# A change to a kernel

A Trainium2 kernel in raw Bass. Each change is traced through the code before it is run; then its result is given, and at the end why.

## The inputs

From the reference program:

~~~python
kernel_name = 'mk_prb_d2_jaxref_r8_b1c2cc'
~~~

The reference program's inputs, by name, type and shape:

~~~text
L0_attn_x: float32 [8, 256, 256]
L0_attn_W: float32 [256, 256]
L0_attn_lam_logit: float32 [4]
L0_attn_eta: float32 [4]
L0_attn_gamma: float32 [256]
L0_attn_beta: float32 [256]
L0_ffn_Wg: float32 [8, 256, 256]
L0_ffn_Wu: float32 [8, 256, 256]
L0_ffn_Wd: float32 [8, 256, 256]
L0_ffn_Ga: float32 [2, 256, 64]
L0_ffn_Gb: float32 [2, 64, 256]
L0_ffn_Ua: float32 [2, 256, 64]
L0_ffn_Ub: float32 [2, 64, 256]
L0_ffn_Da: float32 [2, 256, 64]
L0_ffn_Db: float32 [2, 64, 256]
L0_ffn_Wr: float32 [256, 8]
L0_ffn_temperature: float32 [1]
L1_attn_Wr: float32 [256, 256]
L1_attn_Wk: float32 [256, 256]
L1_attn_Wv: float32 [256, 256]
L1_attn_Wo: float32 [256, 256]
L1_attn_decay: float32 [256]
L1_attn_gn_weight: float32 [256]
L1_attn_gn_bias: float32 [256]
L1_ffn_gate_w: float32 [8, 256]
L1_ffn_expert_w: float32 [8, 256, 256]
L1_ffn_expert_b: float32 [8, 256]
~~~

## The kernel

This version passes the check below. Parts that the changes do not touch are left out, as marked.

~~~python
import math
from contextlib import ExitStack
import numpy as np
import concourse.bass as bass
from concourse import mybir
from concourse.alu_op_type import AluOpType as ALU
F32 = mybir.dt.float32
F32R = mybir.dt.float32r
I32 = mybir.dt.int32
U32 = mybir.dt.uint32
ACT = mybir.ActivationFunctionType
AX = mybir.AxisListType
P = 128
BATCH, TIME, D = 8, 256, 256
E = 8
RANK = 64
LORA = 6
KC = D // P
GB = 2
# ... lines 20 to 26 stand in the diff
BIAS_ROWS = (0, 32, 64)
BIAS_K = 96
LN_EPS = 1e-5
GN_EPS = 1e-5
CENTER = 1.0 / math.e
LOWER = 0.5 - math.log(4.0 / 3.0)
LOWER_LOGIT = math.log(LOWER / (1.0 - LOWER))
ORDER = (2, 3, 4, 5, 6, 7, 0, 1)
# ... lines 35 to 41 stand in the diff
MATS = len(NAMES)
WHOLE = slice(0, TILES)
HALVES = (slice(0, TILES // 2), slice(TILES // 2, TILES))
LORA_NAMES = ("gate0", "up0", "gate1", "up1", "down0", "down1")
# ... lines 46 to 56 left out
        self.eng, self.sem, self.count = eng, sem, 0
# ... lines 58 to 61 left out
def build(nc, x, weights, lora_gu, lora_down, small, bias, gamma_row, beta_row, out):
    ctx = ExitStack()
    with ctx:
        def sb(name, shape, dt=F32):
            return ctx.enter_context(nc.sbuf_tensor(name, shape, dt))
        def sem(name):
            return ctx.enter_context(nc.semaphore(name))
        w_hi = sb("w_hi", [P, MATS, KC, D], F32R)
        w_lo_at = nc.sbuf_base
        w_lo = sb("w_lo", [P, MATS, KC, D], F32R)
        w_raw = nc.alloc_sbuf_tensor_at("w_raw", [P, MATS, KC * D], F32, offset=w_lo_at)
        routers = sb("routers", [P, 2, KC, 2, E], F32R)
        toep_hi = sb("toep_hi", [P, TIME], F32R)
        toep_lo = sb("toep_lo", [P, TIME], F32R)
        gamma = sb("gamma", [P, D])
        beta = sb("beta", [P, D])
        carry_gain = sb("carry_gain", [P, KC, TIME])
# ... lines 79 to 87 left out
        bias_w = sb("bias_w", [BIAS_K, D], F32R)
        bias_raw = sb("bias_raw", [P, D])
        mean_w = bias_raw[:, 0:P]
        xres = sb("xres", [P, TILES, D])
        ln = sb("ln", [P, TILES, D])
        xT_hi = sb("xT_hi", [P, KC, GT], F32R)
        xT_lo = sb("xT_lo", [P, KC, GT], F32R)
        y_at = nc.sbuf_base
        sb("y_area", [P, 2, KC, GT])
        yT_hi = nc.alloc_sbuf_tensor_at("yT_hi", [P, KC, GT], F32R, offset=y_at)
        yT_lo = nc.alloc_sbuf_tensor_at("yT_lo", [P, KC, GT], F32R, offset=y_at + KC * GT * 4)
        gu_factors = nc.alloc_sbuf_tensor_at("gu_factors", [P, 4, D], F32, offset=y_at)
        down_factors = nc.alloc_sbuf_tensor_at("down_factors", [RANK, 4, D], F32, offset=y_at + 4 * D * 4)
        scan_part = nc.alloc_sbuf_tensor_at("scan_part", [P, TILES, D], F32, offset=y_at)
        z_hi = yT_hi[:, :, :].rearrange("p k (b d) -> p k b d", b=GB)
        z_lo = yT_lo[:, :, :].rearrange("p k (b d) -> p k b d", b=GB)
        mid_at = nc.sbuf_base
        mid = sb("mid", [P, KC, GT])
        mid_hi = sb("mid_hi", [P, 2, KC, GT], F32R)
        mid_lo = sb("mid_lo", [P, 2, KC, GT], F32R)
        acc = sb("acc", [P, TILES, D])
# ... lines 109 to 120 left out
        stats1 = sb("stats1", [P, TILES, 6])
# ... lines 122 to 144 left out
        weight0 = sb("weight0", [P, TILES, E])
# ... lines 146 to 151 left out
        G0, U0, G1, U1, D0, D1, M0, M1 = [
            ctx.enter_context(nc.psum_tensor(n, [P, 512], F32))
            for n in ("G0", "U0", "G1", "U1", "D0", "D1", "M0", "M1")]
        GU = [G0, U0, G1, U1]
        DN = [D0, D1]
        MT = [M0, M1]
# ... lines 158 to 203 left out
        scan_added = sem("scan_added")
# ... lines 205 to 207 left out
        silu_ready = sem("silu_ready")
        mid_ready = sem("mid_ready")
        mid_hi_ready = sem("mid_hi_ready")
        mid_lo_ready = sem("mid_lo_ready")
        down_ps = sem("down_ps")
        down_added = sem("down_added")
# ... lines 214 to 217 left out
        logit1_ps = sem("logit1_ps")
# ... lines 219 to 231 left out
        att_hi_ready = sem("att_hi_ready")
        att_lo_ready = sem("att_lo_ready")
        y_ps = sem("y_ps")
# ... lines 235 to 240 stand in the diff
            return tile[:, WHERE[name], k, cols]
        def load_x(eng, g, half):
# ... lines 243 to 248 stand in the diff
        @block.sync
        def _(sp):
            def load_chunk(c):
                first, end = CHUNKS[c]
                sp.dma_start(w_raw[:, first:end, :], weights[:, first:end, :]).then_inc(chunk_loaded[c], 16)
            def load_gu(e):
                rows = slice(e * RANK, (e + 1) * RANK)
# ... lines 256 to 281 left out
        def _(pool):
# ... lines 283 to 290 left out
            nc.gpsimd.affine_select(out=carry_gain[:, 0, :], in_=carry_gain[:, 0, :],
                                    compare_op=ALU.not_equal, fill=1.0, base=0, pattern=[[-1, TIME]],
                                    channel_multiplier=1).then_inc(const_made, 1)
            def add_beta(g):
                pool.wait_ge(xn_ready, at(g, 2, 2))
                pool.wait_ge(xn_act_ready, at(g, 2, 2))
                for t in range(TILES):
                    last = nc.gpsimd.tensor_tensor(xres[:, t, :], xres[:, t, :], beta[:, :], ALU.add)
                last.then_inc(beta_added, 1)
            def split_low(first, end):
                for n in range(first, end):
                    pool.wait_ge(high_ready, n + 1)
                    flat = w_lo[:, n, :, :].rearrange("p k d -> p (k d)")
                    nc.gpsimd.tensor_tensor(flat, w_raw[:, n, :],
                                            w_hi[:, n, :, :].rearrange("p k d -> p (k d)").bitcast(F32),
# ... lines 306 to 311 left out
            pool.wait_ge(mid_ready, at(0, 2 * E, 2 * 1 + 2))
# ... lines 313 to 315 left out
            pool.wait_ge(mid_ready, at(0, 2 * E, 2 * 4 + 1))
# ... lines 317 to 327 left out
            def scan_add(g):
                pool.wait_ge(gamma_loaded, 16)
                for t in range(TILES):
# ... lines 331 to 337 stand in the diff
                        .then_inc(scan_added, 1)
            def att_low(g):
                for c in range(KC):
                    pool.wait_ge(att_hi_ready, at(g, KC, c + 1))
# ... lines 342 to 350 stand in the diff
                    pool.wait_ge(gain_ready, 1)
                    split_low(34, 36)
                    add_beta(1)
# ... lines 354 to 356 left out
        def _(pe):
# ... lines 358 to 363 left out
            def passes(out_ap, pairs, first=True, last=True):
                n = 0
                for a_hi, a_lo, b_hi, b_lo in pairs:
                    for a, b in ((a_hi, b_hi), (a_hi, b_lo), (a_lo, b_hi)):
                        ins = nc.tensor.matmul(out_ap, a, b, start=(first and n == 0),
                                               stop=(last and n == 3 * len(pairs) - 1))
                        n += 1
                return ins
            def lora(i):
                src, row = LORA_FACTORS[i]
                a, b = src[row:row + RANK, 2 * (i % 2), :], src[row:row + RANK, 2 * (i % 2) + 1, :]
                for k in range(KC):
                    ins = nc.tensor.matmul(LORA_PS[i][:, k * D:(k + 1) * D], a[:, k * P:(k + 1) * P], b,
                                           start=True, stop=True)
                ins.then_inc(lora_ps, 1)
            def transpose_x(g):
                for k in range(KC):
                    for t in range(TILES):
                        if k == 0:
                            if t < 2:
                                pe.wait_ge(xn_ready, at(g, 2, t + 1))
                            else:
                                pe.wait_ge(xn_act_ready, at(g, 2, t - 1))
# ... lines 387 to 400 stand in the diff
                    for half in range(2):
                        cols = slice((2 * b + half) * P, (2 * b + half + 1) * P)
                        ins = passes(MT[b][:, half * D:(half + 1) * D],
                                     [(xT_hi[:, k, cols], xT_lo[:, k, cols], w_at(w_hi, "mix", k),
                                       w_at(w_lo, "mix", k)) for k in range(KC)])
                    ins.then_inc(z_ps, 1)
            def scan(g):
                pe.wait_ge(z_lo_ready, at(g, GB, GB))
                now = (toep_hi[:, 0:P], toep_lo[:, 0:P])
                before = (toep_hi[:, P:TIME], toep_lo[:, P:TIME])
                passes(M0[:, :], [(*now, yT_hi[:, 0, :], yT_lo[:, 0, :])]).then_inc(h_ps, 1)
                passes(M1[:, :], [(*before, yT_hi[:, 0, :], yT_lo[:, 0, :]),
                                  (*now, yT_hi[:, 1, :], yT_lo[:, 1, :])]).then_inc(h_ps, 1)
            def first_gate_up():
                for up in range(2):
                    n = WHERE[NAMES[up]]
                    cols = slice(0, P)
                    for k in range(KC):
                        pe.wait_ge(high_ready, n + 1)
                        pe.wait_ge(xT_hi_ready, k + 1)
                        nc.tensor.matmul(GU[up][:, :], w_hi[:, n, k, cols], xT_hi[:, k, :], start=k == 0, stop=False)
                    for k in range(KC):
                        pe.wait_ge(vector_low_ready, n + 1)
                        nc.tensor.matmul(GU[up][:, :], w_lo[:, n, k, cols], xT_hi[:, k, :], start=False, stop=False)
                    for k in range(KC):
                        pe.wait_ge(xT_lo_ready, k + 1)
                        ins = nc.tensor.matmul(GU[up][:, :], w_hi[:, n, k, cols], xT_lo[:, k, :], start=False,
                                               stop=k == KC - 1)
                    ins.then_inc(gu_ps, 1)
            def gate_up(g, e, chunks=range(KC)):
                for q in [2 * c + up for c in chunks for up in range(2)]:
                    c, up = q // 2, q % 2
                    if e:
                        pe.wait_ge(mid_ready if up else silu_ready, at(g, 2 * E, 2 * (e - 1) + c + 1))
                    name = f"{'up' if up else 'gate'}{ORDER[e]}"
                    if c == 0:
                        need(name)
                    passes(GU[q][:, :], [(w_at(w_hi, name, k, slice(c * P, (c + 1) * P)),
                                          w_at(w_lo, name, k, slice(c * P, (c + 1) * P)),
                                          xT_hi[:, k, :], xT_lo[:, k, :]) for k in range(KC)])\
                        .then_inc(gu_ps, 1)
            def down(g, e):
                need(f"down{ORDER[e]}")
                pe.wait_ge(mid_lo_ready, at(g, 2 * E, 2 * e + 2))
                for t in range(TILES):
                    if t % 2 == 0 and e:
                        pe.wait_ge(down_added, at(g, 2 * E, 2 * (e - 1) + t // 2 + 1))
                    cols = slice(t * P, (t + 1) * P)
                    ins = passes(DN[t // 2][:, (t % 2) * D:(t % 2 + 1) * D],
                                 [(mid_hi[:, e % 2, k, cols], mid_lo[:, e % 2, k, cols],
# ... lines 451 to 456 stand in the diff
                    for k in range(KC):
                        ins = nc.tensor.transpose(MT[k][:, t * P:(t + 1) * P], ln[:, t, k * P:(k + 1) * P],
# ... lines 459 to 467 stand in the diff
                    if c == 0:
                        need(name)
                    passes(bank[:, cols], [(w_at(w_hi, name, k, slice(c * P, (c + 1) * P)),
                                            w_at(w_lo, name, k, slice(c * P, (c + 1) * P)),
                                            yT_hi[:, k, cols], yT_lo[:, k, cols]) for k in range(KC)])\
                        .then_inc(rkv_ps, 1)
            def expert_pair(g, job):
# ... lines 475 to 478 left out
                bank = (GU + MT)[job % 6]
# ... lines 480 to 485 left out
                cols = slice(t * P, (t + 1) * P)
                first = WHERE[f"expert{2 * pair}"]
                passes(bank[:, :].rearrange("p (e d) -> p e d", e=2),
                       [(yT_hi[:, k, cols], yT_lo[:, k, cols],
                         w_hi[:, first:first + 2, k, :], w_lo[:, first:first + 2, k, :]) for k in range(KC)])\
# ... lines 491 to 502 left out
            def project_o(g):
# ... lines 504 to 507 left out
                for t in range(TILES):
                    cols = slice(t * P, (t + 1) * P)
                    o = DN[t // 2][:, (t % 2) * D:(t % 2 + 1) * D]
                    nc.tensor.matmul(o, gatesT[:, cols], bias_w[:, :], start=True, stop=False)
                    ins = passes(o, [(att_hi[:, k, cols], att_lo[:, k, cols], w_at(w_hi, "o", k),
                                      w_at(w_lo, "o", k)) for k in range(KC)], first=False)
# ... lines 514 to 516 left out
            for _ in range(WARMUPS):
                nc.tensor.matmul(D1[:, :], xT_lo[:, 0, 0:P], xT_lo[:, 0, :], start=True, stop=True)
            pe.wait_ge(const_made, 5)
            transpose_x(0)
            first_gate_up()
            gate_up(0, 0, [1])
# ... lines 523 to 531 stand in the diff
                        pe.wait_ge(lora_gu_loaded[0], 16)
                        for i in (0, 1):
                            lora(i)
                    if g == 0 and e == 3:
# ... lines 536 to 541 left out
                        pe.wait_ge(lora_down_loaded, 16)
                        for i in (4, 5):
                            lora(i)
                    if e == 1:
# ... lines 546 to 561 stand in the diff
                    router(D0, 0, xT_hi, xT_lo, logit0_ps)
                    transpose_y(g)
                    gate_up(nxt, 0, [1])
                    logits(g)
                    pe.wait_ge(silu_ready, at(nxt, 2 * E, 2))
                    pe.wait_ge(mid_ready, at(nxt, 2 * E, 2))
                    pe.wait_ge(logit0_ready, at(nxt, 1, 1))
                    pe.wait_ge(down_added, at(g, 2 * E, 2 * E))
# ... lines 570 to 586 stand in the diff
                        transpose_gates(g)
                    if job == 5:
                        moments(g, 0)
# ... lines 590 to 597 left out
        def _(act):
            def copy(o, i):
                return nc.scalar.activation(o, i, ACT.Copy)
# ... lines 601 to 603 left out
            def high(n):
# ... lines 605 to 608 left out
                copy(w_hi[:, n, :, :].rearrange("p k d -> p (k d)"), w_raw[:, n, :]).then_inc(high_ready, 1)
            def x_high(g):
                for k in range(KC):
                    act.wait_ge(xT_ps, at(g, KC, k + 1))
                    copy(xT_hi[:, k, :], MT[k][:, :]).then_inc(xT_hi_ready, 1)
            def z_high(g):
                for b in range(GB):
                    act.wait_ge(z_ps, at(g, GB, b + 1))
                    copy(z_hi[:, :, b, :], halves_of(MT[b])).then_inc(z_hi_ready, 1)
            def silu(g, e, c, mid_used=True):
                act.wait_ge(gu_ps, at(g, 4 * E, 4 * e + 2 * c + 1))
                if mid_used:
                    act.wait_ge(mid_lo_ready, at(g, 2 * E, 2 * (e - 1) + c + 1 if e else 0))
                nc.scalar.activation(mid[:, c, :], GU[2 * c][:, :], ACT.Silu).then_inc(silu_ready, 1)
# ... lines 623 to 628 stand in the diff
            def route_exp(g):
                act.wait_ge(route_dve, at(g, 1, 1))
                nc.scalar.activation(th_e[:, 0, :, :], dist[:, :, :], ACT.Tanh, scale=-1.0 / (2 * 0.1))\
# ... lines 632 to 634 left out
            def scan_norm(g):
                act.wait_ge(scan_stats_ready, at(g, 1, 1))
                for t in range(TILES):
                    nc.scalar.activation(scan_part[:, t, :], MT[t % 2][:, (t // 2) * D:(t // 2 + 1) * D],
# ... lines 639 to 646 left out
            nc.scalar.activation(shift0[:, 0:1], temp, ACT.Silu).then_inc(table_loaded, 1)
# ... lines 648 to 655 left out
            silu(0, 0, 0, mid_used=False)
            high(4)
            silu(0, 0, 1, mid_used=False)
# ... lines 659 to 665 left out
            silu(0, 1, 1)
            for c in range(KC):
                mid_high(0, 1, c)
# ... lines 669 to 684 stand in the diff
                            high(n)
                    if e == 2 and nxt is not None:
# ... lines 687 to 692 stand in the diff
                for part, tiles in enumerate([WHOLE] if nxt is not None else HALVES):
                    cols = slice(tiles.start * P, tiles.stop * P)
                    for k in range(KC):
                        act.wait_ge(yT_ps, at(g, KC, KC * part + k + 1))
                        copy(yT_hi[:, k, cols], MT[k][:, cols]).then_inc(yT_hi_ready, 1)
                if nxt is not None:
                    mid_high(nxt, 0, 0)
                    route_start(nxt)
                    silu(nxt, 0, 1)
# ... lines 702 to 708 stand in the diff
                    act.wait_ge(gap_ready, at(g, 1, 1))
                    nc.scalar.activation(th1[:, :], gap[:, :], ACT.Tanh, scale=0.5).then_inc(th1_ready, 1)
                if nxt is not None:
                    tanh_r(0, at(nxt, 2 * E, 1))
                    tanh_gap()
                    route_exp(nxt)
# ... lines 715 to 721 stand in the diff
                act.wait_ge(gain_ready, at(g, 1, 1))
                for c in range(KC):
                    for b in range(GB):
# ... lines 725 to 727 left out
                for c in range(KC):
                    act.wait_ge(normed, at(g, 4, GB * (c + 1)))
                    copy(att_hi[:, c, :], ln[:, 2 * c:2 * c + 2, :].rearrange("p b t -> p (b t)"))\
                        .then_inc(att_hi_ready, 1)
            for g in range(GROUPS):
                group(g, g + 1 if g < GROUPS - 1 else None, split_weights=g == 0)
        @block.vector
        def _(dve):
# ... lines 736 to 742 left out
            def rsqrt(link, y, var, eps, n):
                w, t, q = [newton[:, i, 0:n] for i in range(3)]
                link(v.tensor_scalar(w, var, eps, None, ALU.add))
                link(v.tensor_scalar(y.bitcast(I32), w.bitcast(I32), -0.5, float(0x5F3759DF), ALU.mult, ALU.add))
                link(v.tensor_tensor(t, y, w, ALU.mult))
                link(v.tensor_tensor(t, t, y, ALU.mult))
                link(v.scalar_tensor_tensor(q, t, -10.0 / 3.0, t, ALU.add, ALU.mult))
                link(v.scalar_tensor_tensor(y, q, 5.0, y, ALU.add, ALU.mult))
                link(v.tensor_tensor(t, y, w, ALU.mult))
                link(v.scalar_tensor_tensor(q, t, -0.5 * 0.375 ** 3, y, ALU.mult, ALU.mult))
                link(v.scalar_tensor_tensor(y, q, 1.5 * 0.375, y, ALU.add, ALU.mult))
            def norm_stats(link, tiles, stats, mv, rstd):
                for t in range(TILES):
                    ins = v.bn_stats(stats[:, t, :], tiles[t])
                norm_end(link, ins, stats, mv, rstd)
            def norm_end(link, last_stats, stats, mv, rstd, tiles=WHOLE):
                link(last_stats)
                carry_wait()
                for t in range(tiles.start, tiles.stop):
                    ins = v.bn_aggr(mv[:, t, :], stats[:, t, :])
                link(ins)
                rsqrt(link, rstd[:, tiles], mv[:, tiles, 1], LN_EPS, tiles.stop - tiles.start)
            def low(o, i, hi):
                return v.tensor_tensor(o, i, hi.bitcast(F32), ALU.subtract)
            def x_stats(g):
                for t in range(TILES):
                    if t % 2 == 0:
                        dve.wait_ge(x_loaded[t // 2], at(g, 16, 16))
                    ins = v.bn_stats(stats0[:, t, :], xres[:, t, :])
# ... lines 772 to 781 left out
            def x_low(g):
                for k in range(KC):
                    dve.wait_ge(xT_hi_ready, at(g, KC, k + 1))
                    low(xT_lo[:, k, :], MT[k][:, :], xT_hi[:, k, :]).then_inc(xT_lo_ready, 1)
            def z_low(g):
                for b in range(GB):
                    dve.wait_ge(z_hi_ready, at(g, GB, b + 1))
                    low(z_lo[:, :, b, :], halves_of(MT[b]), z_hi[:, :, b, :]).then_inc(z_lo_ready, 1)
# ... lines 790 to 810 left out
            def route_start(g, bank=D0):
                dve.wait_ge(logit0_ps, at(g, 1, 1))
                front(v.tensor_scalar(halves[:, :, :, :].rearrange("p t a e -> p (t a e)"),
                                      bank[:, 0:TILES * 2 * E], inv_temp[:, 0:1], None, ALU.mult))
                v.tensor_tensor(logit0[:, :, :], halves[:, :, 0, :], halves[:, :, 1, :], ALU.add)\
# ... lines 816 to 820 left out
            def route_middle(g):
                dve.wait_ge(route_act, at(g, 3, 1))
                front(v.tensor_scalar(dist[:, :, :], th0[:, :, :], 0.5, 0.5 - CENTER, ALU.mult, ALU.add))
# ... lines 824 to 826 left out
            def route_best(g):
                dve.wait_ge(route_act, at(g, 3, 3))
                front(v.tensor_scalar(den_e[:, :, :, :], th_e[:, :, :, :], -1.0, 1.0, ALU.mult, ALU.add))
                front(v.reciprocal(den_e[:, :, :, :], den_e[:, :, :, :]))
                front(v.scalar_tensor_tensor(th_e[:, :, :, :].rearrange("p a t e -> p (a t e)"),
                                             th_e[:, :, :, :].rearrange("p a t e -> p (a t e)"), 1.0,
                                             den_e[:, :, :, :].rearrange("p a t e -> p (a t e)"),
                                             ALU.add, ALU.mult))
                front(v.tensor_tensor(w, w, zone[:, :, :], ALU.mult))
                front(v.tensor_reduce(none_in[:, :], w, AX.X, ALU.add))
                front(v.tensor_scalar(none_in[:, :], none_in[:, :], 1e-8, None, ALU.is_lt))
                top_two(front, fall)
            def route_end(g):
                front(v.tensor_tensor(zone[:, :, :], picked[:, :, 0, :], picked[:, :, 1, :], ALU.add))
                front(v.tensor_tensor(fall, fall, zone[:, :, :], ALU.mult))
                def norm(row):
                    front(v.tensor_reduce(sums[:, :], row, AX.X, ALU.add))
# ... lines 844 to 848 left out
                front(v.tensor_scalar(none_in[:, :], none_in[:, :], -1.0, 1.0, ALU.mult, ALU.add))
                front(v.tensor_tensor(w, w, per_tile(none_in[:, :]), ALU.mult))
                front(v.tensor_tensor(w, w, fall, ALU.add))
                norm(w)
                ins = v.tensor_tensor(weight0[:, :, :], w, per_tile(sums[:, :]), ALU.mult)
# ... lines 854 to 858 left out
            def mid_mul(g, e, chunks=range(KC)):
                for c in chunks:
                    dve.wait_ge(silu_ready, at(g, 2 * E, 2 * e + c + 1))
                    dve.wait_ge(gu_ps, at(g, 4 * E, 4 * e + 2 * c + 2))
                    v.tensor_tensor(mid[:, c, :], mid[:, c, :], GU[2 * c + 1][:, :], ALU.mult)\
                        .then_inc(mid_ready, 1)
            def mid_low(g, e, chunks=range(KC)):
                for c in chunks:
                    dve.wait_ge(mid_hi_ready, at(g, 2 * E, 2 * e + c + 1))
                    low(mid_lo[:, e % 2, c, :], mid[:, c, :], mid_hi[:, e % 2, c, :]).then_inc(mid_lo_ready, 1)
            def down_add(g, e, halves=range(2)):
                if e == 0:
                    dve.wait_ge(beta_added, at(g, 1, 1))
                for t in [2 * h + i for h in halves for i in range(2)]:
                    if t % 2 == 0:
                        dve.wait_ge(down_ps, at(g, 2 * E, 2 * e + t // 2 + 1))
                    ins = v.scalar_tensor_tensor(acc[:, t, :], DN[t // 2][:, (t % 2) * D:(t % 2 + 1) * D],
                                                 weight0[:, t, ORDER[e]:ORDER[e] + 1],
                                                 (acc if e else xres)[:, t, :],
# ... lines 878 to 883 stand in the diff
                for t in (2 * h, 2 * h + 1):
                    ins = v.bn_stats(stats1[:, t, :], acc[:, t, :])
                return ins
            def y_norm(g, last_stats, tiles=WHOLE):
                norm_end(back, last_stats, stats1, mv1, rstd1, tiles)
                for t in range(tiles.start, tiles.stop):
                    v.tensor_scalar(ln[:, t, :], acc[:, t, :], mv1[:, t, 0:1], rstd1[:, t:t + 1],
                                    ALU.subtract, ALU.mult).then_inc(yn_ready, 1)
            def y_low(g, part=0, tiles=WHOLE):
                cols = slice(tiles.start * P, tiles.stop * P)
                for k in range(KC):
                    dve.wait_ge(yT_hi_ready, at(g, KC, KC * part + k + 1))
                    low(yT_lo[:, k, cols], MT[k][:, cols], yT_hi[:, k, cols]).then_inc(yT_lo_ready, 1)
            def gates_start(g):
                dve.wait_ge(logit1_ps, at(g, 1, 1))
                back(v.tensor_copy(halves[:, :, :, :].rearrange("p t a e -> p (t a e)"), M1[:, 0:TILES * 2 * E]))
                v.tensor_tensor(logit1[:, :, :], halves[:, :, 0, :], halves[:, :, 1, :], ALU.add)\
# ... lines 901 to 904 left out
            def gates_end(g):
                dve.wait_ge(th1_ready, at(g, 1, 1))
                v.tensor_scalar(top_w[:, :, 0], th1[:, :], 0.5, 0.5, ALU.mult, ALU.add)
                back(v.tensor_scalar(top_w[:, :, 1], th1[:, :], -0.5, 0.5, ALU.mult, ALU.add))
                back(v.tensor_tensor(picked[:, :, :, :], picked[:, :, :, :],
                                     top_w[:, :, :].unsqueeze(3).broadcast_to([P, TILES, 2, E]), ALU.mult))
                back(v.tensor_tensor(gates[:, :, :], picked[:, :, 0, :], picked[:, :, 1, :], ALU.add))
            def spread_gates(g):
                back(v.memset(gates_wide, 0.0))
                parts = gates_wide.rearrange("p t (n c) -> p t n c", n=len(BIAS_ROWS))[:, :, :, 0:E]
                for n in range(3):
                    ins = v.tensor_copy(parts[:, :, n, :].bitcast(F32R), gates[:, :, :])
                back(ins)
                low(parts[:, :, 2, :].bitcast(F32R), gates[:, :, :], parts[:, :, 2, :].bitcast(F32R))\
                    .then_inc(gates_ready, 1)
            def attention(g, c, parts=1):
                dve.wait_ge(rkv_ps, at(g, 6, 6 * (parts - 1) + 3 * c + 2))
                back(v.tensor_tensor(att[:, c, :, :], GU[2 * c + 1][:, :].rearrange("p (b t) -> p b t", b=GB),
                                     carry_gain[:, c, :].unsqueeze(1).broadcast_to([P, GB, TIME]), ALU.mult))
                dve.wait_ge(rkv_ps, at(g, 6, 6 * (parts - 1) + 3 * c + 3))
                back(v.tensor_tensor(att[:, c, :, :], att[:, c, :, :],
                                     DN[c][:, :].rearrange("p (b t) -> p b t", b=GB), ALU.mult))
                for b in range(GB):
                    ins = v.tensor_tensor_scan(att[:, c, b, :], decay[:, c:c + 1].broadcast_to([P, TIME]),
                                               att[:, c, b, :], 0.0, ALU.mult, ALU.add)
                back(ins)
                dve.wait_ge(r_ready, at(g, KC, c + 1))
                v.scalar_tensor_tensor(ln[:, 2 * c:2 * c + 2, :].rearrange("p b t -> p (b t)"), mid[:, c, :], 1.0,
                                       ln[:, 2 * c:2 * c + 2, :].rearrange("p b t -> p (b t)"),
                                       ALU.add, ALU.mult).then_inc(att_out, 1)
                dve.wait_ge(att_out, at(g, KC, c + 1))
                for b in range(GB):
                    ins = v.bn_stats(stats_g[:, b, 6 * c:6 * c + 6], att[:, c, b, :])
# ... lines 938 to 943 left out
            def moments_middle(g):
# ... lines 945 to 948 left out
                v.tensor_tensor(spread_g[:, :], spread_g[:, :], mv_g[:, :, 1], ALU.add)\
# ... lines 950 to 959 left out
            def pair_add(g, job):
                pair, t = job // TILES, job % TILES
                dve.wait_ge(y_ps, at(g, JOBS, job + 1))
                for i in range(2):
                    if i:
                        back(ins)
                    ins = v.scalar_tensor_tensor(acc[:, t, :], (GU + MT)[job % 6][:, i * D:(i + 1) * D],
                                                 gates[:, t, 2 * pair + i:2 * pair + i + 1], acc[:, t, :],
                                                 ALU.mult, ALU.add)
                ins.then_inc(y_added, 1)
            def result(g):
                dve.wait_ge(y_added, at(g, JOBS, JOBS))
                for t in range(TILES):
                    if t % 2 == 0:
                        dve.wait_ge(proj_ps, at(g, 2, t // 2 + 1))
                    v.tensor_tensor(ln[:, t, :], acc[:, t, :], DN[t // 2][:, (t % 2) * D:(t % 2 + 1) * D],
                                    ALU.add).then_inc(result_ready, 1)
            def make_scan_matrix(scans):
                if 0 in scans:
                    dve.wait_ge(lam_tanh, 1)
                    dve.wait_ge(const_made, 5)
                    setup(v.tensor_scalar(lam[:, 0, :], lam[:, 0, :], 0.5, 0.5, ALU.mult, ALU.add))
                unit, run = carry_gain[:, 0, :], carry_gain[:, 1, :]
                for k in scans:
                    setup(v.tensor_tensor_scan(run, lam[:, 0, k:k + 1].broadcast_to([P, TIME]), unit, 0.0,
                                               ALU.mult, ALU.add))
                    setup(v.scalar_tensor_tensor(gamma[:, :], run, lam[:, 1, k:k + 1],
                                                 gamma[:, :] if k else unit, ALU.mult, ALU.add))
                if SCANS - 1 in scans:
                    setup(v.tensor_copy(toep_hi[:, :], gamma[:, :]))
                    low(toep_lo[:, :], gamma[:, :], toep_hi[:, :]).then_inc(toep_made, 1)
            def make_carry_gain(c):
                if c == 0:
                    dve.wait_ge(toep_made, 1)
                    dve.wait_ge(decay_tanh, 1)
                    setup(v.tensor_scalar(decay, decay, 0.5, 0.5, ALU.mult, ALU.add))
                    setup(v.tensor_scalar(decay, decay, 1e-7, None, ALU.max))
                p = carry_gain[:, c, :]
                d = decay[:, c:c + 1].broadcast_to([P, TIME - 1])
                setup(v.memset(p[:, 0:1], 1.0))
                setup(v.tensor_tensor_scan(p[:, 1:TIME], d, d, 1.0, ALU.mult, ALU.min))
                setup(v.tensor_scalar(p, p, 1e10, 1.0, ALU.mult, ALU.min))
            def split_routers():
                dve.wait_ge(small_loaded, 16)
                setup(v.reciprocal(inv_temp[:, :], temp))
                hi, lo = [routers[:, :, :, part, :].rearrange("p n k e -> p (n k) e") for part in range(2)]
                setup(v.tensor_copy(hi, router_raw))
                low(lo, router_raw, hi).then_inc(routers_ready, 1)
            def add_lora(i):
# ... lines 1009 to 1011 left out
                v.tensor_tensor(w_raw[:, n, :], w_raw[:, n, :], LORA_PS[i][:, :], ALU.add).then_inc(lora_added, 1)
            def vector_low(n):
                dve.wait_ge(high_ready, n + 1)
                low(w_lo[:, n, :, :].rearrange("p k d -> p (k d)"), w_raw[:, n, :],
                    w_hi[:, n, :, :].rearrange("p k d -> p (k d)")).then_inc(vector_low_ready, 1)
            v.memset(xT_lo[:, 0, :].bitcast(F32), 0.0).then_inc(warm_made, 1)
# ... lines 1018 to 1024 left out
            mid_low(0, 0)
            route_start(0, M0)
            mid_mul(0, 1, [0])
            route_middle(0)
# ... lines 1029 to 1035 stand in the diff
                            add_lora(2 * e - 6)
                            add_lora(2 * e - 5)
# ... lines 1038 to 1070 stand in the diff
                    y_norm(g, y_add(g, 1))
                    mid_mul(nxt, 0, [0])
                    y_low(g)
# ... lines 1074 to 1077 left out
                if nxt is not None:
# ... lines 1079 to 1083 left out
                else:
                    attention(g, 0, parts=2)
                    gates_start(g)
                    attention(g, 1, parts=2)
# ... lines 1088 to 1096 left out
                if nxt is not None:
# ... lines 1098 to 1101 left out
def kernel(L0_attn_x, L0_attn_W, L0_attn_lam_logit, L0_attn_eta, L0_attn_gamma, L0_attn_beta, L0_ffn_Wg,
# ... lines 1103 to 1110 left out
    for e in range(E):
        mats[f"gate{e}"], mats[f"up{e}"], mats[f"down{e}"] = a(L0_ffn_Wg)[e], a(L0_ffn_Wu)[e], a(L0_ffn_Wd)[e]
        mats[f"expert{e}"] = a(L1_ffn_expert_w)[e]
    weights = np.ascontiguousarray(
        np.stack([mats[n] for n in NAMES]).reshape(MATS, KC, P, D).transpose(2, 0, 1, 3).reshape(P, MATS, KC * D))
# ... lines 1116 to 1120 left out
    router = np.stack([a(L0_ffn_Wr).reshape(KC, P, E), a(L1_ffn_gate_w).T.reshape(KC, P, E)]).transpose(2, 0, 1, 3)
# ... lines 1122 to 1125 left out
    small = np.concatenate([router.reshape(P, -1), np.broadcast_to(rows, (P, rows.size)), channel.reshape(P, -1)],
                           axis=1)
    arrays = {
        "x": a(L0_attn_x).reshape(BATCH * TIME, D),
# ... lines 1130 to 1134 left out
        "gamma_row": a(L0_attn_gamma).reshape(1, D),
# ... lines 1136 to 1145 left out
~~~

## The check

Each version is built for the chip and then run in the instruction-level simulator with its race detector on. The run must end, and the outputs must be finite and agree with the reference within bounds. A version can fail by a data race, a semaphore race, a deadlock, NaN or inf, wrong values, a read of memory that it has not written, or a refusal by the build. The simulator fills memory that was never written with NaN and refuses most reads of bytes that still belong to an earlier tile. The race detector takes semaphore waits and drains, with what follows from them, as order. Queue order serves between TensorE's matmuls and transposes, except in the row-tile case below; on another engine it does not order a compute instruction's write after an earlier compute instruction's read, whatever the distance. It also counts as data races, when nothing orders them, two engines on one PSUM bank and 32-partition quadrant, reads included; two matmuls from different row tiles of one tiling mode into one bank and quadrant; and two Pool instructions in which different Q7 cores both read or both write the same 16 partitions, the cores being counted from each operand's start partition. A wait on an engine's compute instruction covers its earlier compute instructions. Most reads of SBUF or PSUM bytes last written under another tensor's name are refused, padding included.

## Change 1, to the kernel above

~~~diff
--- before.py
+++ after.py
@@ -20,7 +20,9 @@
 GT = GB * TIME
 TILES = GT // P
 GROUPS = BATCH // GB
-SCAN_STEP = 5
+SCAN_AT = (5, 3, 3, 3)
+NORM_AT = (4, 5, 5, 5)
+UNITS = {(6, 0): 0, (7, 0): 1, (6, 1): 2, (7, 1): 3}
 SCANS = 4
 PAIRS = E // 2
 JOBS = PAIRS * TILES
@@ -35,7 +37,7 @@
 NAMES = [f"gate{ORDER[0]}", f"up{ORDER[0]}"]
 for _s in range(1, E):
     NAMES += [f"gate{ORDER[_s]}", f"up{ORDER[_s]}", f"down{ORDER[_s - 1]}"]
-    if _s == SCAN_STEP:
+    if _s == SCAN_AT[0]:
         NAMES += ["mix"]
 NAMES += [f"down{ORDER[E - 1]}", "r", "k", "v"] + [f"expert{_e}" for _e in range(E)] + ["o"]
 WHERE = {name: n for n, name in enumerate(NAMES)}
@@ -235,6 +237,13 @@
         y_added = sem("y_added")
         proj_ps = sem("proj_ps")
         result_ready = sem("result_ready")
+        half_gu_ps = sem("half_gu_ps")
+        half_silu_ready = sem("half_silu_ready")
+        half_mid_ready = sem("half_mid_ready")
+        half_mid_hi_ready = sem("half_mid_hi_ready")
+        half_mid_lo_ready = sem("half_mid_lo_ready")
+        half_down_ps = sem("half_down_ps")
+        half_down_added = sem("half_down_added")
         def at(g, per, n):
             return g * per + n
         def w_at(tile, name, k, cols=slice(0, D)):
@@ -243,6 +252,8 @@
             rows = x[bass.ds(g * GT + half * 2 * P, 2 * P), :]
             eng.dma_start(xres[:, 2 * half:2 * half + 2, :], rows.rearrange("(t p) d -> p t d", p=P))\
                 .then_inc(x_loaded[half], 16)
+        def half_cols(h):
+            return slice(h * TIME, (h + 1) * TIME)
         def halves_of(bank):
             return bank[:, :].rearrange("p (n d) -> p n d", n=2)
         block = ctx.enter_context(nc.Block())
@@ -331,7 +342,7 @@
                     pool.wait_ge(scan_normed, at(g, TILES, t + 1))
                     nc.gpsimd.tensor_tensor(scan_part[:, t, :], scan_part[:, t, :], gamma[:, :], ALU.mult)\
                         .then_inc(scan_scaled, 1)
-                pool.wait_ge(down_added, at(g, 2 * E, 2 * SCAN_STEP + 2))
+                pool.wait_ge(down_added, at(g, 2 * E, 2 * (SCAN_AT[g] + (g > 0)) + 2))
                 for t in range(TILES):
                     pool.wait_ge(scan_scaled, at(g, TILES, t + 1))
                     nc.gpsimd.tensor_tensor(acc[:, t, :], acc[:, t, :], scan_part[:, t, :], ALU.add)\
@@ -342,9 +353,9 @@
                     nc.gpsimd.tensor_tensor(att_lo[:, c, :], ln[:, 2 * c:2 * c + 2, :].rearrange("p b t -> p (b t)"),
                                             att_hi[:, c, :].bitcast(F32), ALU.subtract).then_inc(att_lo_ready, 1)
             for g in range(GROUPS):
+                scan_add(g)
                 if 0 < g < GROUPS - 1:
                     add_beta(g + 1)
-                scan_add(g)
                 if g == 0:
                     pool.wait_ge(yn_ready, TILES)
                     split_low(30, 32)
@@ -387,14 +398,15 @@
                         ins = nc.tensor.transpose(MT[k][:, t * P:(t + 1) * P], ln[:, t, k * P:(k + 1) * P],
                                                   ident[:, :])
                     ins.then_inc(xT_ps, 1)
-            def router(bank, layer, hi, lo, done):
-                for t in range(TILES):
+            def router(bank, layer, hi, lo, done, tiles=WHOLE):
+                for t in range(tiles.start, tiles.stop):
                     cols = slice(t * P, (t + 1) * P)
                     for n, (part, k) in enumerate([(part, k) for part in (hi, lo) for k in range(KC)]):
                         ins = nc.tensor.matmul(bank[:, t * 2 * E:(t + 1) * 2 * E], part[:, k, cols],
                                                routers[:, layer, k, :, :].rearrange("p a e -> p (a e)"),
                                                start=n == 0, stop=n == 2 * KC - 1)
-                ins.then_inc(done, 1)
+                if tiles.stop == TILES:
+                    ins.then_inc(done, 1)
             def scan_input(g):
                 need("mix")
                 for b in range(GB):
@@ -451,6 +463,32 @@
                                    w_at(w_hi, f"down{ORDER[e]}", k), w_at(w_lo, f"down{ORDER[e]}", k)) for k in range(KC)])
                     if t % 2:
                         ins.then_inc(down_ps, 1)
+            def gate_up_half(g, e, h, chunks=range(KC)):
+                cols = half_cols(h)
+                for c in chunks:
+                    for up in range(2):
+                        if e == 6:
+                            pe.wait_ge(mid_ready if up else silu_ready, at(g, 2 * E, 2 * (e - 1) + c + 1))
+                        else:
+                            pe.wait_ge(half_mid_ready if up else half_silu_ready, 2 * UNITS[e - 1, h] + c + 1)
+                        name = f"{'up' if up else 'gate'}{ORDER[e]}"
+                        passes(GU[2 * c + up][:, cols], [(w_at(w_hi, name, k, slice(c * P, (c + 1) * P)),
+                                                          w_at(w_lo, name, k, slice(c * P, (c + 1) * P)),
+                                                          xT_hi[:, k, cols], xT_lo[:, k, cols]) for k in range(KC)])\
+                            .then_inc(half_gu_ps, 1)
+            def down_half(g, e, h):
+                pe.wait_ge(half_mid_lo_ready, 2 * UNITS[e, h] + 2)
+                if e == 6:
+                    pe.wait_ge(down_added, at(g, 2 * E, 2 * (e - 1) + h + 1))
+                else:
+                    pe.wait_ge(half_down_added, UNITS[e - 1, h] + 1)
+                for i in range(2):
+                    cols = slice((2 * h + i) * P, (2 * h + i + 1) * P)
+                    ins = passes(DN[h][:, i * D:(i + 1) * D],
+                                 [(mid_hi[:, e % 2, k, cols], mid_lo[:, e % 2, k, cols],
+                                   w_at(w_hi, f"down{ORDER[e]}", k), w_at(w_lo, f"down{ORDER[e]}", k))
+                                  for k in range(KC)])
+                ins.then_inc(half_down_ps, 1)
             def transpose_y(g, tiles=WHOLE):
                 for t in range(tiles.start, tiles.stop):
                     pe.wait_ge(yn_ready, at(g, TILES, t + 1))
@@ -459,9 +497,9 @@
                                                   ident[:, :])
                         if t == tiles.stop - 1:
                             ins.then_inc(yT_ps, 1)
-            def logits(g, parts=1):
+            def logits(g, parts=1, tiles=WHOLE):
                 pe.wait_ge(yT_lo_ready, at(g, KC, KC * parts))
-                router(M1, 1, yT_hi, yT_lo, logit1_ps)
+                router(M1, 1, yT_hi, yT_lo, logit1_ps, tiles)
             def project_rkv(g, c, tiles=WHOLE):
                 cols = slice(tiles.start * P, tiles.stop * P)
                 for name, bank in (("r", GU[2 * c]), ("k", GU[2 * c + 1]), ("v", DN[c])):
@@ -523,9 +561,9 @@
             pe.wait_ge(routers_ready, 1)
             router(M0, 0, xT_hi, xT_lo, logit0_ps)
             def group(g, nxt):
-                for e in range(1, E):
+                for e in range(1, E if nxt is not None else 6):
                     gate_up(g, e)
-                    if e == SCAN_STEP + 1:
+                    if e == SCAN_AT[g] + 1:
                         scan(g)
                     if g == 0 and e == 2:
                         pe.wait_ge(logit0_ready, 1)
@@ -546,16 +584,16 @@
                         pe.wait_ge(logit0_ready, at(g, 1, 1))
                         pe.wait_ge(result_ready, at(g, TILES, 0) + TILES)
                     down(g, e - 1)
-                    if e == SCAN_STEP:
+                    if e == SCAN_AT[g]:
                         pe.wait_ge(lora_added, LORA)
                         scan_input(g)
                     if e == E - 1 and nxt is not None:
                         pe.wait_ge(scan_normed, at(g, TILES, TILES))
                         transpose_x(nxt)
-                down(g, E - 1)
-                pe.wait_ge(silu_ready, at(g, 2 * E, 2 * E))
-                pe.wait_ge(mid_ready, at(g, 2 * E, 2 * E))
                 if nxt is not None:
+                    down(g, E - 1)
+                    pe.wait_ge(silu_ready, at(g, 2 * E, 2 * E))
+                    pe.wait_ge(mid_ready, at(g, 2 * E, 2 * E))
                     pe.wait_ge(xT_lo_ready, at(nxt, KC, KC))
                     gate_up(nxt, 0, [0])
                     pe.wait_ge(down_added, at(g, 2 * E, 2 * E - 1))
@@ -570,17 +608,31 @@
                     for c in range(KC):
                         project_rkv(g, c)
                 else:
+                    gate_up_half(g, 6, 0)
+                    down(g, 5)
+                    gate_up_half(g, 7, 0)
+                    down_half(g, 6, 0)
+                    gate_up_half(g, 6, 1, [0])
+                    down_half(g, 7, 0)
+                    gate_up_half(g, 6, 1, [1])
+                    gate_up_half(g, 7, 1)
+                    down_half(g, 6, 1)
                     pe.wait_ge(scan_normed, at(g, TILES, TILES))
                     transpose_y(g, HALVES[0])
+                    down_half(g, 7, 1)
                     pe.wait_ge(yT_lo_ready, at(g, KC, KC))
-                    pe.wait_ge(down_added, at(g, 2 * E, 2 * E))
+                    pe.wait_ge(half_down_added, UNITS[7, 0] + 1)
                     project_rkv(g, 0, HALVES[0])
+                    pe.wait_ge(half_down_added, UNITS[7, 1] + 1)
+                    project_rkv(g, 1, HALVES[0])
                     transpose_y(g, HALVES[1])
-                    project_rkv(g, 1, HALVES[0])
+                    logits(g, 1, HALVES[0])
                     pe.wait_ge(yT_lo_ready, at(g, KC, 2 * KC))
+                    pe.wait_ge(half_silu_ready, 2 * UNITS[7, 1] + 2)
+                    pe.wait_ge(half_mid_ready, 2 * UNITS[7, 1] + 2)
                     project_rkv(g, 0, HALVES[1])
-                    logits(g, parts=2)
                     project_rkv(g, 1, HALVES[1])
+                    logits(g, 2, HALVES[1])
                 for job in range(JOBS):
                     expert_pair(g, job)
                     if job == 4:
@@ -623,6 +675,18 @@
             def mid_high(g, e, c):
                 act.wait_ge(mid_ready, at(g, 2 * E, 2 * e + c + 1))
                 copy(mid_hi[:, e % 2, c, :], mid[:, c, :]).then_inc(mid_hi_ready, 1)
+            def silu_half(g, e, h, c):
+                cols = half_cols(h)
+                act.wait_ge(half_gu_ps, 4 * UNITS[e, h] + 2 * c + 1)
+                if e == 6:
+                    act.wait_ge(mid_lo_ready, at(g, 2 * E, 2 * (e - 1) + c + 1))
+                else:
+                    act.wait_ge(half_mid_lo_ready, 2 * UNITS[e - 1, h] + c + 1)
+                nc.scalar.activation(mid[:, c, cols], GU[2 * c][:, cols], ACT.Silu).then_inc(half_silu_ready, 1)
+            def mid_high_half(g, e, h, c):
+                cols = half_cols(h)
+                act.wait_ge(half_mid_ready, 2 * UNITS[e, h] + c + 1)
+                copy(mid_hi[:, e % 2, c, cols], mid[:, c, cols]).then_inc(half_mid_hi_ready, 1)
             def route_start(g):
                 act.wait_ge(logit0_ready, at(g, 1, 1))
                 nc.scalar.activation(th0[:, :, :], logit0[:, :, :], ACT.Tanh, scale=0.5).then_inc(route_act, 1)
@@ -669,16 +733,16 @@
             for n in range(7, 10):
                 high(n)
             def group(g, nxt, split_weights=False):
-                for e in range(2 if split_weights else 1, E):
-                    if e == SCAN_STEP + 2:
+                for e in range(2 if split_weights else 1, E if nxt is not None else 6):
+                    if e == SCAN_AT[g] + 2:
                         scan_norm(g)
                     silu(g, e, 0)
                     silu(g, e, 1)
                     for c in range(KC):
                         mid_high(g, e, c)
-                    if e == SCAN_STEP and nxt is not None:
+                    if e == NORM_AT[g] + 1 and nxt is not None:
                         x_norm(nxt)
-                    if e == SCAN_STEP:
+                    if e == SCAN_AT[g]:
                         z_high(g)
                     if split_weights:
                         for n in range(HIGH_BY[e - 1], HIGH_BY[e]):
@@ -687,6 +751,13 @@
                         act.wait_ge(down_added, at(g, 2 * E, 2))
                         for half in range(2):
                             load_x(act, nxt, half)
+                if nxt is None:
+                    for h in range(2):
+                        for e in (6, 7):
+                            for c in range(KC):
+                                silu_half(g, e, h, c)
+                            for c in range(KC):
+                                mid_high_half(g, e, h, c)
                 if nxt is not None:
                     x_high(nxt)
                     silu(nxt, 0, 0)
@@ -702,7 +773,7 @@
                     mid_high(nxt, 0, 1)
                 def tanh_r(c, mid_used, parts=1):
                     act.wait_ge(rkv_ps, at(g, 6, 3 * c + 1 + 6 * (parts - 1)))
-                    act.wait_ge(mid_lo_ready, mid_used)
+                    act.wait_ge(mid_lo_ready if parts == 1 else half_mid_lo_ready, mid_used)
                     nc.scalar.activation(mid[:, c, :], GU[2 * c][:, :], ACT.Tanh, scale=0.5)\
                         .then_inc(r_ready, 1)
                 def tanh_gap():
@@ -715,7 +786,7 @@
                     tanh_r(1, at(nxt, 2 * E, 2))
                 else:
                     for c in range(KC):
-                        tanh_r(c, at(g, 2 * E, 2 * E), parts=2)
+                        tanh_r(c, 2 * UNITS[7, 1] + 2, parts=2)
                     tanh_gap()
                 act.wait_ge(gatesT_ps, at(g, 1, 1))
                 copy(gatesT[:, :], D0[0:BIAS_K, :]).then_inc(gatesT_ready, 1)
@@ -878,6 +949,35 @@
                                                  ALU.mult, ALU.add)
                     if t % 2:
                         ins.then_inc(down_added, 1)
+            def mid_mul_half(g, e, h, c):
+                cols = half_cols(h)
+                dve.wait_ge(half_silu_ready, 2 * UNITS[e, h] + c + 1)
+                dve.wait_ge(half_gu_ps, 4 * UNITS[e, h] + 2 * c + 2)
+                v.tensor_tensor(mid[:, c, cols], mid[:, c, cols], GU[2 * c + 1][:, cols], ALU.mult)\
+                    .then_inc(half_mid_ready, 1)
+            def mid_low_half(g, e, h):
+                cols = half_cols(h)
+                for c in range(KC):
+                    dve.wait_ge(half_mid_hi_ready, 2 * UNITS[e, h] + c + 1)
+                    low(mid_lo[:, e % 2, c, cols], mid[:, c, cols], mid_hi[:, e % 2, c, cols])\
+                        .then_inc(half_mid_lo_ready, 1)
+            def down_add_half(g, e, h):
+                dve.wait_ge(half_down_ps, UNITS[e, h] + 1)
+                if e == 6:
+                    dve.wait_ge(down_added, at(g, 2 * E, 2 * (e - 1) + h + 1))
+                else:
+                    dve.wait_ge(half_down_added, UNITS[e - 1, h] + 1)
+                for i in range(2):
+                    t = 2 * h + i
+                    ins = v.scalar_tensor_tensor(acc[:, t, :], DN[h][:, i * D:(i + 1) * D],
+                                                 weight0[:, t, ORDER[e]:ORDER[e] + 1], acc[:, t, :],
+                                                 ALU.mult, ALU.add)
+                ins.then_inc(half_down_added, 1)
+            def y_stats_half(g, h):
+                dve.wait_ge(half_down_added, UNITS[7, h] + 1)
+                for t in (2 * h, 2 * h + 1):
+                    ins = v.bn_stats(stats1[:, t, :], acc[:, t, :])
+                return ins
             def y_add(g, h):
                 down_add(g, E - 1, [h])
                 dve.wait_ge(down_added, at(g, 2 * E, 2 * (E - 1) + h + 1))
@@ -1029,7 +1129,7 @@
             route_best(0)
             mid_mul(0, 1, [1])
             def group(g, nxt, first=False):
-                for e in range(1, E):
+                for e in range(1, E if nxt is not None else 6):
                     if not (first and e == 1):
                         mid_mul(g, e, [0])
                         if first and e in (3, 4, 5):
@@ -1038,33 +1138,50 @@
                         if first and e in (6, 7):
                             vector_low(VECTOR_LOW[2 * e - 10])
                             vector_low(VECTOR_LOW[2 * e - 9])
-                        if e == SCAN_STEP - 1 and nxt is not None:
+                        if e == NORM_AT[g] and nxt is not None:
                             dve.wait_ge(stored, at(g, 16 * TILES, 16 * TILES))
                             stats = x_stats(nxt)
                         mid_mul(g, e, [1])
                     mid_low(g, e)
                     if e == 1:
                         route_end(g)
-                    if e == SCAN_STEP + 1:
+                    if e == SCAN_AT[g] + 1:
                         scan_stats(g)
-                    if e == E - 1:
+                    if e == SCAN_AT[g] + (3 if g else 2):
                         dve.wait_ge(scan_added, at(g, TILES, TILES))
                     down_add(g, e - 1)
-                    if e == SCAN_STEP - 1 and nxt is not None:
+                    if e == NORM_AT[g] and nxt is not None:
                         x_norm(nxt, stats)
-                    if e == SCAN_STEP:
+                    if e == SCAN_AT[g]:
                         z_low(g)
                     if first and e in (3, 5):
                         make_carry_gain((e - 3) // 2)
                 if nxt is not None:
                     x_low(nxt)
                 if nxt is None:
-                    stats = y_add(g, 0)
+                    for c in range(KC):
+                        mid_mul_half(g, 6, 0, c)
+                    mid_low_half(g, 6, 0)
+                    dve.wait_ge(scan_added, at(g, TILES, TILES))
+                    down_add(g, 5)
+                    for c in range(KC):
+                        mid_mul_half(g, 7, 0, c)
+                    mid_low_half(g, 7, 0)
+                    down_add_half(g, 6, 0)
+                    mid_mul_half(g, 6, 1, 0)
+                    down_add_half(g, 7, 0)
+                    stats = y_stats_half(g, 0)
+                    mid_mul_half(g, 6, 1, 1)
+                    mid_low_half(g, 6, 1)
                     dve.wait_ge(stored, at(g, 16 * TILES, 16 * TILES))
                     y_norm(g, stats, HALVES[0])
-                    stats = y_add(g, 1)
+                    for c in range(KC):
+                        mid_mul_half(g, 7, 1, c)
+                    mid_low_half(g, 7, 1)
+                    down_add_half(g, 6, 1)
                     y_low(g, 0, HALVES[0])
-                    y_norm(g, stats, HALVES[1])
+                    down_add_half(g, 7, 1)
+                    y_norm(g, y_stats_half(g, 1), HALVES[1])
                     y_low(g, 1, HALVES[1])
                 else:
                     y_add(g, 0)
~~~

### Trace

1. Hunks in order.
- Constants: `SCAN_STEP = 5` becomes `SCAN_AT = (5, 3, 3, 3)`, `NORM_AT = (4, 5, 5, 5)`, and `UNITS` for the four half-units.
- `NAMES`: "mix" is still placed after step 5.
- Seven `half_*` semaphores and `half_cols(h)`, columns h·256 to (h+1)·256.
- Pool: the `down_added` wait in `scan_add` changes, and `scan_add(g)` now precedes `add_beta(g + 1)`.
- PE: `router` and `logits` take `tiles`; new `gate_up_half` (GU banks) and `down_half` (DN[h]); the scan moves; group 3 loops only to e=5; new tail.
- ACT: `silu_half`, `mid_high_half`; `scan_norm`, `x_norm`, `z_high` move; `tanh_r` waits on `half_mid_lo_ready` for g=3.
- DVE: five half functions; `x_stats`, `x_norm`, `scan_stats`, `z_low` and the `scan_added` wait move; new tail.

2. Sizes. GT=512, TILES=4, GROUPS=4, KC=2, 2E=16. Each of G0, U0, G1, U1 is [128, 512] fp32, one 2 KiB bank, and both column halves lie in it across all four quadrants. The Trainium skill, PSUM — Partial Sum Buffer, states that two engines on one bank and quadrant collide even at disjoint columns, so guards go by bank. The check counts the same as a data race.

3. Group 0. The scan stays at 5 on all engines. DVE waits for `scan_added` at e=7 as before, and Pool waits for `down_added` at 2·5+2=12 as before. ACT `x_norm(nxt)` is at `NORM_AT[0] + 1`=5 and DVE at 4, the old values. Group 0 is unchanged.

4. Groups 1 and 2, scan chain. PE runs `scan_input` at e=3 and `scan` at e=4. ACT runs `z_high` at e=3 and `scan_norm` at the start of e=5. DVE runs `z_low` at e=3, `scan_stats` at e=4, and waits for `scan_added` at e=6. Pool waits for `down_added` at offset 2·(3+1)+2=10, which is the end of `down_add(g, 4)`, issued at DVE e=5. The next writer of `acc`, `down_add(g, 5)`, sits behind the `scan_added` wait at e=6, so Pool's update of `acc` is fenced on both sides. Does it deadlock? `down_add(g, 4)` needs PE `down(g, 4)` at e=5, which needs `mid_lo_ready` of expert 4 only. No cycle shows.

5. Does the earlier `z` write over `yT_hi`, or the earlier M0/M1 write, overtake the previous group's readers? PE waits at e=1 for `result_ready` at `at(g, TILES, 0) + TILES`. The `pair_add` loop for the expert jobs of group g−1 is in lines left out. `result` itself waits for `y_added` at JOBS, so the e=1 wait covers `pair_add`'s reads of MT and, through `y_ps`, the matmul reads of `yT`. `z_high` waits on `z_ps`, issued at e=3, after that wait. This holds as far as printed.

6. Pool order. `add_beta(g + 1)` waits on `xn_ready` and `xn_act_ready`, produced at DVE e=5 and ACT e=6. `scan_add(g)` comes first and needs `scan_normed` (ACT e=5) and `down_added` offset 10 (DVE e=5). Neither depends on `beta_added` of g+1, which is first awaited in `down_add(g + 1, 0)`. The swap closes no cycle. The bodies of both `x_norm` are left out.

7. Group 3 counts, base 48. The loop ends at e=5, so `silu_ready`, `mid_ready` and `mid_lo_ready` stop at 60. `gate_up_half(3, 6, h)` waits for 48+10+c+1 = 59 or 60, which are reached. `down_add(3, 5)` brings `down_added` to 60, and `down_half(3, 6, h)` waits for 59+h. `half_gu_ps` rises 4 per unit in PE order 0, 1, 2 (c0, then c1), 3, which matches ACT's order h=0: e=6, 7, then h=1: e=6, 7, and DVE's order. `half_down_ps` order is (6,0), (7,0), (6,1), (7,1) on PE and on DVE. The counts agree with `UNITS`.

8. Unit 0 on the GU banks. `gate_up_half(3, 6, 0)` writes G0 after `silu_ready` 59, the last ACT read of G0, and U0 after `mid_ready` 59, the last DVE read. G1 and U1 use 60. The banks are free.

9. Unit 1. `gate_up_half(3, 7, 0)` waits on `half_silu_ready` at `2 * UNITS[6, 0] + c + 1` = 1 for G0 and 2 for G1, and on `half_mid_ready` 1 and 2 for U0 and U1. These are unit 0's reads of the same banks. Ordered.

10. Unit 2, `gate_up_half(g, 6, 1, [0])`. Here e == 6, so the only waits are `silu_ready` 59 and `mid_ready` 59, met long before. It writes `G0[:, 256:512]`, then `U0[:, 256:512]`. The last readers of those banks are unit 1's: ACT `silu_half(3, 7, 0, 0)` reads `G0[:, 0:256]` after `half_gu_ps` 5, raising `half_silu_ready` to 3, and DVE `mid_mul_half(3, 7, 0, 0)` reads `U0[:, 0:256]`, raising `half_mid_ready` to 3. Does PE wait for either, directly or through another wait?

11. PE's waits between `gate_up_half(g, 7, 0)` and this call are those of `down_half(g, 6, 0)`.
- `half_mid_lo_ready` ≥ 2 comes from DVE `mid_low_half(3, 6, 0)`. It covers DVE up to that point and ACT up to `mid_high_half(3, 6, 0, 1)`. On ACT, `silu_half(3, 7, 0, 0)` comes after that instruction. On DVE, `mid_mul_half(3, 7, 0, c)` comes after it too.
- `down_added` ≥ 59 comes from the first half of `down_add(g, 5)`. In DVE order this lies before `mid_mul_half(g, 7, 0, c)`. It also carries the `scan_added` wait, which reaches ACT only up to `scan_norm` at e=5.
- Inside `gate_up_half(3, 7, 0)` the waits reach only 2 on either half semaphore.

No wait reaches `half_silu_ready` 3 or `half_mid_ready` 3. The reverse order does not hold either, since `silu_half(3, 7, 0, 0)` waits for `half_gu_ps` 5, while unit 2's G0 write raises it to 9. The PE write into G0 and the ACT read of G0 are unordered, on one bank and all quadrants. The same holds for U0 against DVE. The lines of these accesses and of PE's own waits named above are printed.

12. `gate_up_half(g, 6, 1, [1])` follows `down_half(g, 7, 0)`, which waits for `half_mid_lo_ready` ≥ 4. That covers unit 1's reads of G1 and U1, so this call is ordered. Unit 3 waits for 5 and 6, unit 2's reads.

13. The tail. `project_rkv(g, 0, HALVES[0])` writes G0, U0 and D0 after `down_half(g, 7, 1)` waited for `half_mid_lo_ready` 8, and after `half_down_added` 2 for D0. D1 follows `half_down_added` 4. `transpose_y(g, HALVES[1])` writes MT after `yT_lo_ready` covers the first-half reads. `logits(g, 1, HALVES[0])` writes `M1[:, 0:32]` right after that transpose, waiting only for `yT_lo_ready` at offset 2. ACT's second-half copy and DVE's `y_low(g, 1, ...)` read `M1[:, 256:512]` once `yT_ps` rises, with nothing ordering them against these matmuls. This is a second bank conflict, met later.

14. Operands and space. The half slices are unit-step, with N=256 fp32 inside one bank. DVE takes one PSUM input per instruction. No SBUF is added. Seven semaphores are added, and the full list is left out, so the total cannot be formed.

15. Weighing. No deadlock or count mismatch shows in steps 3 to 9. The first fault in program order is step 11: PE writes G0 and U0 in `gate_up_half(g, 6, 1, [0])` with no order against ACT's and DVE's reads of the same banks for unit (7, 0). The gap exists on every schedule. The M1 conflict of step 13 ranks second. The run is expected to stop on a PSUM bank data race in the last group.

Verdict before the run: it fails with a data race (chance of passing: 6 in 100).

### Result

The version failed with a data race.

~~~text
PsumBankConflict: PSUM bank conflict (core 0): PE WRITE(G0) and the earlier Activation READ(G0) both use PSUM bank 0, partitions 0-31, and nothing orders them: the earlier instruction is Activation instruction #262 and engine PE is only synchronized with Activation instructions through #261.
Prior Instruction I-4065 : ACT Activation wait:S[half_mid_lo_ready]>=1 out=[dt.float32@mid_set:[[1024, 128], [1, 256]]] in=[dt.float32@G0_set:[[512, 128], [1, 256]], 0, 1, 0] func=ActivationFunctionType.Silu  update:S[half_silu_ready]++1
Current Instruction I-3138 :  PE Matmult wait:S[silu_ready]>=59 out=[dt.float32@G0_set+256:[[512, 128], [1, 256]]] in=[dt.float32r@xT_hi_set+256:[[1024, 128], [1, 256]], dt.float32r@w_hi_set+9216:[[18944, 128], [1, 128]]] start_tensor_calc=True stop_tensor_calc=False tile_size=(128, 128) tile_position=(0, 0) 
~~~

## Trying a fix

Step 11 found this. PE is `gate_up_half(g, 6, 1, [0])`, waiting `silu_ready`>=59; Activation #262 is unit (7, 0)'s `G0` read, waiting `half_mid_lo_ready`>=1. Unit (6, 1) needs `half_silu_ready` and `half_mid_ready` of `UNITS[7, 0]`. Step 13's `M1` conflict is mended by issuing the first-half logits before the second transposes.

~~~diff
--- before.py
+++ after.py
@@ -468,5 +468,7 @@
                 for c in chunks:
                     for up in range(2):
-                        if e == 6:
+                        if e == 6 and h == 1:
+                            pe.wait_ge(half_mid_ready if up else half_silu_ready, 2 * UNITS[7, 0] + c + 1)
+                        elif e == 6:
                             pe.wait_ge(mid_ready if up else silu_ready, at(g, 2 * E, 2 * (e - 1) + c + 1))
                         else:
@@ -626,6 +628,6 @@
                     pe.wait_ge(half_down_added, UNITS[7, 1] + 1)
                     project_rkv(g, 1, HALVES[0])
+                    logits(g, 1, HALVES[0])
                     transpose_y(g, HALVES[1])
-                    logits(g, 1, HALVES[0])
                     pe.wait_ge(yT_lo_ready, at(g, KC, 2 * KC))
                     pe.wait_ge(half_silu_ready, 2 * UNITS[7, 1] + 2)
~~~

Counts 3 and 4 cover unit (7, 0)'s reads and are raised before ACT or DVE needs unit (6, 1), so no cycle forms. With the swap, the `M1` reads of the second half follow the first-half logits through `yT_ps`, and the earlier reads are behind `yT_lo_ready`. The transposes leave columns 0 to 31 intact. Waits in the left-out part of `expert_pair` may still expect counts that group 3 no longer reaches; that is the main risk. Chance of passing: 83 in 100.

The patched version passed the check.

The run confirms that the two hunks together pass; the patched version was not run on a chip. The first hunk cures the reported conflict, giving up only the overlap of unit (6, 1)'s first writes with unit (7, 0)'s reads. Its wait for count 4 adds nothing beyond `half_mid_lo_ready` 4 in `down_half(g, 7, 0)`. No run tested the `logits` swap alone. The forecast's risk about `expert_pair` was a guess at left-out lines and did not come true.

## Why change 1 failed

The rule comes from the message and from the Trainium skill, PSUM — Partial Sum Buffer, which agree: two engines on one bank and quadrant collide even at disjoint columns. Before the change, from `e` = 2 on, the full-width `gate_up` waited for expert `e - 1`, the bank's last reader in the printed lines.

By that page, a chip raises `PSUM_COLLISION` if the two accesses overlap in time, and the colliding reads mostly return wrong data; whether they overlap was not tested on a chip.

The trace in hindsight. Steps 10 and 11 named the reported pair. Three steps hold false words, none decisive.
- Step 1, "five half functions": DVE gains four.
- Step 4, "needs `mid_lo_ready` of expert 4 only": `down(g, 4)` also calls `need` and waits for `down_added` at offsets 7 and 8.
- Step 11, "reaches ACT only up to `scan_norm`": Pool also waits for `down_added` 58, which follows `mid_low(3, 5)` and reaches `mid_high(3, 5, 1)`, still before I-4065.

Step 5 rested on left-out lines: the `result_ready` wait is already 4 at g=0. Step 6 rested on the unseen `x_norm` bodies. The patched version keeps these lines and the seven semaphores, which settles steps 5, 6 and 14 for the simulator. Step 13's M1 conflict was mended before any run could report it.

To carry over. When work is split into column halves that share one PSUM bank, list each bank's writers and readers in issue order. Check that each matmul write and each access by another engine to the same bank and quadrant are ordered one way or the other, directly or through other waits, even where their columns differ.
